# A change to a kernel

A Trainium2 kernel in raw Bass. Each change is traced through the code before it is run; then its result is given, and at the end why.

## The inputs

From the reference program:

~~~python
kernel_name = 'mk_seq_preln_d1_jaxref_r8_23dd58'
~~~

The reference program's inputs, by name, type and shape:

~~~text
L0_attn_hidden: float32 [8, 512, 128]
L0_attn_w_norm_in: float32 [128]
L0_attn_w_in_proj: float32 [128, 1544]
L0_attn_conv_w: float32 [256, 1, 4]
L0_attn_conv_b: float32 [256]
L0_attn_w_dt: float32 [8, 256]
L0_attn_b_dt: float32 [256]
L0_attn_A_log: float32 [8]
L0_attn_D: float32 [8]
L0_attn_w_norm_out: float32 [256]
L0_attn_w_out_proj: float32 [256, 128]
L0_ffn_gate_w: float32 [128, 4]
L0_ffn_gate_b: float32 [4]
L0_ffn_sw1: float32 [2, 128, 512]
L0_ffn_sb1: float32 [2, 512]
L0_ffn_sw2: float32 [2, 512, 128]
L0_ffn_sb2: float32 [2, 128]
L0_ffn_rw1: float32 [4, 128, 512]
L0_ffn_rb1: float32 [4, 512]
L0_ffn_rw2: float32 [4, 512, 128]
L0_ffn_rb2: float32 [4, 128]
~~~

## The kernel

This version passes the check below. Parts that the changes do not touch are left out, as marked.

~~~python
from contextlib import ExitStack
import numpy as np
import concourse.bass as bass
from concourse import mybir
ALU = mybir.AluOpType
ACT = mybir.ActivationFunctionType
AX_X = mybir.AxisListType.X
F32 = mybir.dt.float32
F32R = mybir.dt.float32r
BF16 = mybir.dt.bfloat16
P = 128
NCH = 4
SEQ = NCH * P
DI = 256
NB = DI // P
NH = 8
NP = NH // 2
HD = DI // NH
NS = 64
NG = 6
NE = 4
NF = 4
# ... lines 23 to 26 left out
CHUNKS_FROM = 12
# ... lines 28 to 32 left out
def nth(s, per, k):
    if isinstance(s, int) and s * per + k <= 0:
        return None
    return s * per + k
def is_seq(s, n):
    return isinstance(s, int) and s == n
def build(nc, a, out):
    n_seq = a["hidden"].shape[0]
    x_dram = a["hidden"].rearrange("s (c p) d -> s p c d", p=P)
    out_dram = out.rearrange("s (c p) d -> s p c d", p=P)
    with ExitStack() as ctx:
        def sb(name, shape, dt=F32):
            return ctx.enter_context(nc.sbuf_tensor(name, shape, dt))
        def sem(name):
            return ctx.enter_context(nc.semaphore(name))
        bank = [ctx.enter_context(nc.psum_tensor(f"bank{i}", [P, 512], F32)) for i in range(8)]
        HID = bank[0:2]
# ... lines 50 to 67 stand in the diff
        BT = sb("BT", [P, NP, SEQ])
        CT = sb("CT", [P, NP, SEQ])
        w_raw = CT[:].rearrange("p n t -> p (n t)")[:, 0:1544]
# ... lines 71 to 77 left out
        b2r = cols[:, 26:30]
# ... lines 79 to 101 left out
        def late_part(n):
            used[0] += n
            return late[:, used[0] - n:used[0]]
# ... lines 105 to 120 left out
        cv = sb("cv", [P, NB, SEQ])
        xs = sb("xs", [P, NCH, DI])
        szT = sb("szT", [P, NB, SEQ])
# ... lines 124 to 141 stand in the diff
        sq = sb("sq", [P, NB, SEQ])
# ... lines 143 to 156 left out
        gexp = sb("gexp", [P, NCH, NE])
        gsum = sb("gsum", [P, NCH])
        gw_n = sb("gw_n", [P, NCH, NE])
# ... lines 160 to 171 stand in the diff
        term = late_part(SEQ)
# ... lines 173 to 178 stand in the diff
        cols_psum, cols_set, wdt_col_set, wdtT_psum, wdtT_set = (sem(n) for n in ("cols_psum", "cols_set", "wdt_col_set", "wdtT_psum", "wdtT_set"))
        wdt_psum, wh_set, wdth_set, weights_set = (sem(n) for n in ("wdt_psum", "wh_set", "wdth_set", "weights_set"))
        a_exp_set, a_neg_set, b2_set, w_out_set = (sem(n) for n in ("a_exp_set", "a_neg_set", "b2_set", "w_out_set"))
        gfold_psum, gfold_set, gwh_set, gwl_set = (sem(n) for n in ("gfold_psum", "gfold_set", "gwh_set", "gwl_set"))
# ... lines 183 to 199 left out
        c_ready = sem("c_ready")
        c2_ready = sem("c2_ready")
# ... lines 202 to 207 left out
        dt_log = sem("dt_log")
# ... lines 209 to 222 stand in the diff
        btok_ready = sem("btok_ready")
        g_psum = sem("g_psum")
        mg_ready = sem("mg_ready")
        xw_ready = sem("xw_ready")
        y_psum = sem("y_psum")
        s_psum = sem("s_psum")
        state_step = sem("state_step")
        y_steps = sem("y_steps")
# ... lines 231 to 249 left out
        gate_steps = sem("gate_steps")
# ... lines 251 to 258 stand in the diff
        second_done = sem("second_done")
        shared_ready = sem("shared_ready")
        term_ready = sem("term_ready")
        acc_ready = sem("acc_ready")
        outT_psum = sem("outT_psum")
        out_ready = sem("out_ready")
        out_stored = sem("out_stored")
# ... lines 266 to 268 left out
        def bodies(eng, opening, body):
            opening()
            body(1, 0, None)
            body(2, 1, 0)
            with eng.Fori(3, n_seq - 1) as s:
                body(s, s - 1, s - 2)
            body(n_seq - 1, n_seq - 2, n_seq - 3)
            body(None, n_seq - 1, n_seq - 2)
            body(None, None, n_seq - 1)
# ... lines 278 to 280 left out
        def at(k):
            return slice(k * P, (k + 1) * P)
        @block.sync
        def _(sp_eng):
# ... lines 285 to 297 left out
            for h in range(NH):
                q, b = h % 4, h // 4
# ... lines 300 to 313 stand in the diff
            mm = nc.tensor.matmul
            def split(dst, stat_h, stat_l, mov_h, mov_l):
                mm(dst, stat_h, mov_l, start=True, stop=False)
                mm(dst, stat_l, mov_h, start=False, stop=False)
                return mm(dst, stat_h, mov_h, start=False, stop=True)
            def keep_busy(dst, n):
                for _ in range(n):
                    mm(dst[:], w1h[:, 0, 0:P], w1h[:, 1, :], start=True, stop=True)
            def keep_busy_early(n):
                for _ in range(n):
# ... lines 324 to 330 stand in the diff
                ins.then_inc(hnT_psum, 1)
            def proj(s, j):
                dst = MAIN[j % 4 if j > 1 else 1]
                if j == 1 and is_seq(s, 0):
                    dst = MAIN[0]
# ... lines 336 to 339 left out
                if j == 1 and not is_seq(s, 0):
                    pe.wait_ge(xpad_ready, nth(s, 2, 1))
# ... lines 342 to 348 stand in the diff
                    pe.wait_ge(xpad_ready, nth(s, 2, 2))
# ... lines 350 to 353 left out
                if j >= 10:
                    dst = MAIN[j - 10]
# ... lines 356 to 370 left out
            def x_tokens(s, i):
# ... lines 372 to 374 left out
                for j in range(2):
                    for b in range(NB):
                        ins = nc.tensor.transpose(MAIN[2 + i][:, at(2 * j + b)], yT[:, b, at(2 * i + j)], ident[:])
                ins.then_inc(xtok_psum, 1)
            def lcs(s, prev, older):
                if older is not None:
                    pe.wait_ge(out_ready, nth(older, 1, 1))
# ... lines 382 to 428 stand in the diff
                    for hf in range(2):
                        q = slice(NS * hf, NS * hf + NS)
# ... lines 431 to 443 stand in the diff
                    for n in range(NP):
                        ins = mm(MAIN[1][:, n * 64:(n + 1) * 64], btok[:, at(n)], xw[:, n, :, :].rearrange("p t d -> p (t d)"),
# ... lines 446 to 452 stand in the diff
                        for k in range(2):
                            n = 2 * b + k
                            mm(MAIN[0][64 * k:64 * k + 64, at(b)], state[:, (c - 1) % 2, n, :], CTe[:, n, :], start=True, stop=False)
                    if b == 0:
                        pe.wait_ge(mg_ready, nth(s, 8, 2 * c + 2))
                    for q in range(4):
                        h = 4 * b + q
                        ins = mm(MAIN[0][HD * q:HD * q + HD, at(b)], xs[:, c, h * HD:(h + 1) * HD], mg[:, h % 2, h // 2, :],
                                 start=c == 0, stop=True)
# ... lines 462 to 468 stand in the diff
                if c == NCH - 1:
                    ins.then_inc(ssq_psum, 1)
            def out_projection(s, c):
                if c == 0:
                    pe.wait_ge(mg_ready, nth(s, 8, 8))
# ... lines 474 to 478 left out
            def f_transposes(s, prev):
                for c in range(NCH):
                    pe.wait_ge(fn_ready, nth(prev, 4, c + 1))
                    ins = nc.tensor.transpose(TR[:, at(c)], fn[:, c, :], ident[:])
                ins.then_inc(fT_psum, 1)
            def gate(prev):
                pe.wait_ge(fTl_ready, nth(prev, 1, 1))
                for c in range(NCH):
                    ins = split(TR[:, c * NE:(c + 1) * NE], fTh[:, at(c)], fTl[:, at(c)], gwh[:], gwl[:])
                ins.then_inc(gate_psum, 1)
# ... lines 489 to 506 stand in the diff
                g, k = divmod(b, NF)
# ... lines 508 to 511 left out
                split(HID[b % 2][:], w1h[:, g, at(k)], w1l[:, g, at(k)], fTh[:], fTl[:]).then_inc(hid_psum, 1)
            def second(prev, b):
# ... lines 514 to 525 left out
                if is_seq(prev, 0) and b == 0:
                    pe.wait_ge(w2l_set, NG)
                mm(FOUT[:], w2h[:, g, k, :], act_l[:, r, :], start=begins, stop=False)
# ... lines 529 to 535 stand in the diff
            def fold_weights(g):
# ... lines 537 to 557 left out
            def scan_part(s, prev, older, i):
                if i == 2:
                    proj(s, 2)
                    proj(s, 3)
                if i == 3:
                    proj(s, 4)
                if i == 4:
                    proj(s, 5)
                    proj(s, 6)
                    proj(s, 7)
                if i in (5, 6):
                    proj(s, i + 3)
                    x_tokens(s, i - 5)
                if i == 7:
                    proj(s, 10)
                    proj(s, 11)
                if i in (8, 9):
# ... lines 575 to 593 stand in the diff
                        if c == NCH - 2 and not is_seq(s, n_seq - 1):
                            hn_transposes(s + 1)
            def body(s, prev, older):
                for i in range(NBLK):
                    if s is None and prev is not None and 0 < i <= LATE:
                        keep_busy(MAIN[0], 4)
                    if is_seq(s, 1) and i in (0, 1, 3):
                        keep_busy(FOUT, 4)
# ... lines 602 to 617 stand in the diff
                        first(*new)
                    if prev is not None and i == LATE - 1:
                        f_transposes(s, prev)
                    if old := block_at(i - LAG, prev, older):
                        second(*old)
                if prev is not None:
                    second(prev, NBLK - LATE - 2)
                    second(prev, NBLK - LATE - 1)
                if s is not None:
                    scan_end(s)
# ... lines 628 to 634 left out
            def opening():
# ... lines 636 to 657 left out
                lcs(0, None, None)
# ... lines 659 to 675 stand in the diff
                    if c == 0:
# ... lines 677 to 684 left out
        def _(act):
# ... lines 686 to 719 left out
            def softplus(s):
# ... lines 721 to 723 left out
                nc.scalar.activation(sp[:], sp[:], ACT.Ln, bias=1.0).then_inc(dt_log, 1)
            def gate_exps(prev):
                act.wait_ge(gate_logits, nth(prev, 2, 2))
                nc.scalar.activation(gexp[:], lg[:], ACT.Exp).then_inc(gate_exp, 1)
# ... lines 728 to 741 stand in the diff
                    act.wait_ge(second_done, v)
                nc.scalar.activation(act_h[:, b % RING, :], HID[b % 2][:], ACT.Relu).then_inc(act_h_ready, 1)
            def keep_x1(prev, older):
                if older is not None:
                    act.wait_ge(out_ready, nth(older, 1, 1))
                act.wait_ge(x1_ready, nth(prev, 4, 4))
                nc.scalar.copy(x1_kept[:], x1).then_inc(x1_kept_ready, 1)
            def shared_out(prev):
# ... lines 750 to 752 left out
                nc.scalar.activation(acc, FOUT[:], ACT.Identity, bias=b2sum[:], scale=0.5).then_inc(shared_ready, 1)
# ... lines 754 to 776 stand in the diff
                    act.wait_ge(ssq_psum, v)
                nc.scalar.activation(sq[:, :, at(c)], yT[:, :, at(c)], ACT.Square).then_inc(sq_ready, 1)
            def scan_part(s, i):
                if i == 2:
                    nc.scalar.preload_act_table_set("silu_and_others")
                if i in (3, 4):
                    silu_z(s, i - 3)
                    silu_x(s, i - 3)
                if i == 4:
                    b_copy(s, 0)
                    b_copy(s, 1)
                if i in (5, 6):
                    b_copy(s, i - 3)
                    xs_copy(s, i - 5)
                if i in (7, 8, 9):
                    c_copy(s, i - 6)
                if i == 9:
                    chunk_decays(s)
                if i >= CHUNKS_FROM:
                    c, step = divmod(i - CHUNKS_FROM, 3)
                    if step == 0:
                        decays(s, c)
                    if step == 1:
                        if c > 0:
                            squares(s, c - 1)
                        if c < NCH - 1:
                            growth(s, c + 1)
                        elif not is_seq(s, n_seq - 1):
                            x_copy(s + 1, 0)
                    if step == 2 and c == NCH - 2 and not is_seq(s, n_seq - 1):
                        hT(s + 1)
            def body(s, prev, older):
# ... lines 809 to 817 stand in the diff
                        keep_x1(prev, older)
                    if new := block_at(i, prev, older):
                        relu(*new)
                    if s is not None and i == 4:
                        nc.scalar.preload_act_table_set("natural_log_exp_and_others")
                        softplus(s)
                    if prev is not None and i == 6:
                        gate_exps(prev)
                    if prev is not None and i == 7 + LATE + LAG:
                        shared_out(prev)
                if s is not None:
                    scan_end(s)
# ... lines 830 to 892 left out
        def _(dve):
# ... lines 894 to 964 left out
            def dt_decay(s):
                dve.wait_ge(dt_log, nth(s, 1, 1))
                v_.tensor_tensor(dtv[:], dtv[:], sp[:], ALU.max).then_inc(dt_steps, 1)
# ... lines 968 to 992 stand in the diff
            def attend(s, c, step):
                if step == 1:
                    for hf in range(2):
                        dve.wait_ge(g_psum, nth(s, 8, 2 * c + hf + 1))
# ... lines 997 to 1009 stand in the diff
                        dve.wait_ge(s_psum, nth(s, 3, c + 1))
                        own = MAIN[1][:, 0:256].rearrange("p (n d) -> p n d", n=NP)
# ... lines 1012 to 1057 left out
            def logits(prev):
# ... lines 1059 to 1061 left out
                dve.wait_ge(gate_logits, nth(prev, 2, 1))
# ... lines 1063 to 1069 stand in the diff
                v_.reciprocal(gsum[:], gsum[:]).then_inc(gate_steps, 1)
                step(2)
                v_.tensor_tensor(gw_n[:], gexp[:], gsum[:].unsqueeze(2).to_broadcast([P, NCH, NE]), ALU.mult).then_inc(gate_steps, 1)
# ... lines 1073 to 1078 left out
                v_.tensor_tensor(level[:].rearrange("p c e j -> p c (e j)"), level[:].rearrange("p c e j -> p c (e j)"),
                                 lower[:].rearrange("p e j -> p (e j)").unsqueeze(1).to_broadcast([P, NCH, NE * NE]),
                                 ALU.mult).then_inc(gate_steps, 1)
                step(6)
                v_.tensor_tensor(above[:], above[:], level[:], ALU.max).then_inc(gate_steps, 1)
# ... lines 1084 to 1096 stand in the diff
                v_.scalar_tensor_tensor(act_l[:, r, :], HID[b % 2][:], 0.0, f(act_h[:, r, :]), ALU.max, ALU.subtract)\
# ... lines 1098 to 1107 stand in the diff
                if (v := nth(prev, 16, 0)) is not None:
                    dve.wait_ge(out_stored, v)
                v_.tensor_tensor(out_t.rearrange("p c d -> p (c d)"), TR[:], x1_kept[:].rearrange("p c d -> p (c d)"), ALU.add)\
                    .then_inc(out_ready, 1)
            def scan_part(s, i):
                last = is_seq(s, n_seq - 1)
                if i == 7:
# ... lines 1115 to 1124 stand in the diff
                    attend(s, *divmod(i - CHUNKS_FROM, 3))
                if i == 15 and not last:
                    norm1(s + 1)
                if i == 18 and not last:
                    norm1_apply(s + 1)
            def body(s, prev, older):
# ... lines 1131 to 1174 left out
            def opening():
# ... lines 1176 to 1196 left out
                dt_decay(0)
# ... lines 1198 to 1206 stand in the diff
                for i in range(CHUNKS_FROM, NBLK):
                    c, step = divmod(i - CHUNKS_FROM, 3)
# ... lines 1209 to 1222 left out
        def _(pool):
# ... lines 1224 to 1232 left out
            def opening():
                for t, v in ((ident, 0.0), (half, -0.5), (state, 0.0)):
                    g.memset(t[:], v).then_inc(zeros_set, 1)
                g.memset(xpad[:, :, 0:TAPS - 1], 0.0).then_inc(zeros_set, 1)
# ... lines 1237 to 1264 stand in the diff
                        weigh(0, c)
                        if c > 0:
                            grown(0, c)
                    if i == 16:
                        rsqrt1(1)
                    if step == 2 and c < NCH - 1:
                        w2_low(2 * c)
                        w2_low(2 * c + 1)
                rsqrt_y(0)
# ... lines 1274 to 1279 left out
            def grown(s, c):
                pool.wait_ge(grow_ready, nth(s, 3, c))
                if c == 1:
                    pool.wait_ge(c_ready, nth(s, 1, 1))
# ... lines 1284 to 1290 stand in the diff
                        pool.wait_ge(xs_ready, nth(s, 2, 2))
                    pool.wait_ge(decay_ready, nth(s, 8, 2 * c + hf + 1))
                    if c < NCH - 1:
# ... lines 1294 to 1303 stand in the diff
                if e == 0:
# ... lines 1305 to 1307 left out
                g.tensor_tensor(acc, acc, term, ALU.add).then_inc(acc_ready, 1)
            def body(s, prev, older):
                last = is_seq(s, n_seq - 1)
                if prev is not None:
                    rsqrt2(prev)
                if older is not None:
                    add_term(older, 3)
                for i in range(CHUNKS_FROM, NBLK):
                    c, step = divmod(i - CHUNKS_FROM, 3)
                    if s is not None and step == 0:
                        weigh(s, c)
                        if c > 0:
                            grown(s, c)
                    if s is not None and i == 16 and not last:
                        rsqrt1(s + 1)
                    if prev is not None and i in (15 + LAG, 19 + LAG):
                        add_term(prev, (i - 15 - LAG) // 4)
                if prev is not None:
                    add_term(prev, 2)
                if s is not None:
                    rsqrt_y(s)
# ... lines 1329 to 1331 left out
def kernel(**inputs):
# ... lines 1333 to 1337 left out
    for name in ["L0_attn_" + n for n in _INS] + ["L0_ffn_" + n for n in _FFN]:
        v = np.ascontiguousarray(inputs[name])
        arrays[name + "_dram"] = v
        args[name.split("_", 2)[2]] = nc.dram_tensor(name + "_dram", v.shape, _mybir.dt.from_np(v.dtype), kind="ExternalInput").ap()
    out = nc.dram_tensor("out_dram", inputs["L0_attn_hidden"].shape, _mybir.dt.float32, kind="ExternalOutput").ap()
# ... lines 1343 to 1345 left out
~~~

## The check

Each version is built for the chip and then run in the instruction-level simulator with its race detector on. The run must end, and the outputs must be finite and agree with the reference within bounds. A version can fail by a data race, a semaphore race, a deadlock, NaN or inf, wrong values, a read of memory that it has not written, or a refusal by the build. The simulator fills memory that was never written with NaN and refuses most reads of bytes that still belong to an earlier tile.

## Change 1, to the kernel above

~~~diff
--- before.py
+++ after.py
@@ -50,18 +50,13 @@
         FOUT = bank[2]
         TR = bank[3]
         MAIN = bank[4:8]
-        TR_BF = TR[:, 0:256].bitcast(BF16)
-        B2_BF = MAIN[2][:, 0:256].bitcast(BF16)
+        lc_dram = nc.dram_tensor("lc_rows", [P, P], F32, kind="Internal").ap()
+        gk_dram = nc.dram_tensor("gk_rows", [P, P], F32, kind="Internal").ap()
         ident = sb("ident", [P, P])
-        ident_bf = sb("ident_bf", [P, P], BF16)
         ones = sb("ones", [P, P])
         center = sb("center", [P, P])
         upto = sb("upto", [P, P])
         turn = sb("turn", [P, 2])
-        pick_head = sb("pick_head", [3 * NH, NH, P], BF16)
-        pick_expert = sb("pick_expert", [3 * NE, NE, P], BF16)
-        one_head = sb("one_head", [3 * NH, NH])
-        one_expert = sb("one_expert", [3 * NE, NE])
         lower = sb("lower", [P, NE, NE])
         carrier = sb("carrier", [P, RING + 1])
         half = sb("half", [P, 8])
@@ -124,18 +119,14 @@
         dtv = sb("dtv", [P, NCH, DI])
         sp = sb("sp", [P, NCH, DI])
         dsum = sb("dsum", [P, NCH * NH])
-        dta = sb("dta", [P, NCH * NH])
+        dta = sb("dta", [P, (NCH - 1) * NH + 32])
         lneg = sb("lneg", [P, NCH, NH])
-        tdx = sb("tdx", [P, NCH, NP])
-        rem1 = sb("rem1", [P, NCH, NH])
-        rem2 = sb("rem2", [P, NCH, NH])
-        lparts = sb("lparts", [P, NCH, 3, NH], BF16)
-        lT = sb("lT", [3 * NH, SEQ], BF16)
+        lcsT = sb("lcsT", [P, P])
         btok = sb("btok", [P, NP * P])
-        decay = sb("decay", [P, 2, NP, P])
+        seg = sb("seg", [P, 2, NH, P])
         mg = sb("mg", [P, 2, NP, P])
         xw = sb("xw", [P, NP, 2, HD])
-        grow = sb("grow", [P, NP, P])
+        grow = sb("grow", [P, 2, NP, P])
         CTe = sb("CTe", [P, NP, P])
         state = sb("state", [P, 2, NP, 2 * HD])
         state_m = sb("state_m", [P, NP, 2 * HD])
@@ -160,12 +151,9 @@
         above = sb("above", [P, NCH, NE, NE])
         level = sb("level", [P, NCH, NE, NE])
         rank = sb("rank", [P, NCH * NE])
-        kept = sb("kept", [P, NCH, NE])
-        grem1 = sb("grem1", [P, NCH, NE])
-        grem2 = sb("grem2", [P, NCH, NE])
-        gparts = sb("gparts", [P, NCH, 3, NE], BF16)
-        gT = sb("gT", [3 * NE, SEQ], BF16)
-        wbc = late_part(NE * SEQ).rearrange("p (e t) -> p e t", e=NE)
+        kept = sb("kept", [P, (NCH - 1) * NE + 32])
+        gT = sb("gT", [P, P])
+        wbc = late_part(NE * SEQ).rearrange("p (c e t) -> p c e t", c=NCH, e=NE)
         act_h = sb("act_h", [P, RING, SEQ], F32R)
         act_l = sb("act_l", [P, RING, SEQ], F32R)
         acc = late_part(SEQ)
@@ -173,6 +161,8 @@
         out_t = late_part(NCH * P).rearrange("p (c d) -> p c d", c=NCH)
         def f(ap):
             return ap.bitcast(F32)
+        def decay(c):
+            return seg[:, c % 2].rearrange("p (n t) l -> p t n l", t=2)
         rows_in, wn_in_in, win_in, wdt_in, small_in, d_in = (sem(n) for n in ("rows_in", "wn_in_in", "win_in", "wdt_in", "small_in", "d_in"))
         bdt_in, alog_in, conv_in, wf1_in, wf2_in = (sem(n) for n in ("bdt_in", "alog_in", "conv_in", "wf1_in", "wf2_in"))
         zeros_set, tables_set = sem("zeros_set"), sem("tables_set")
@@ -209,14 +199,11 @@
         dt_steps = sem("dt_steps")
         lcs_psum = sem("lcs_psum")
         lneg_ready = sem("lneg_ready")
-        tdx_ready = sem("tdx_ready")
-        grow_psum = sem("grow_psum")
         grow_ready = sem("grow_ready")
         cte_ready = sem("cte_ready")
-        lpart_steps = sem("lpart_steps")
-        lT_psum = sem("lT_psum")
         lT_ready = sem("lT_ready")
-        seg_psum = sem("seg_psum")
+        lc_written = sem("lc_written")
+        seg_in = [sem("seg_even_in"), sem("seg_odd_in")]
         decay_ready = sem("decay_ready")
         decay_masked = sem("decay_masked")
         btok_psum = sem("btok_psum")
@@ -251,8 +238,8 @@
         gate_kept = sem("gate_kept")
         gT_psum = sem("gT_psum")
         gT_ready = sem("gT_ready")
-        wbc_psum = sem("wbc_psum")
-        wbc_ready = sem("wbc_ready")
+        gk_written = sem("gk_written")
+        wbc_in = sem("wbc_in")
         hid_psum = sem("hid_psum")
         act_h_ready = sem("act_h_ready")
         act_l_ready = sem("act_l_ready")
@@ -300,14 +287,50 @@
                 sp_eng.dma_start(d_col[q * HD:(q + 1) * HD, b:b + 1], a["D"][h:h + 1].partition_broadcast(HD)).then_inc(d_in, 16)
             def opening():
                 body(0, None, None)
+            def segments(s, c):
+                sp_eng.dma_start(seg[:, c % 2].rearrange("p h l -> p (h l)"),
+                                 lc_dram[32 * c:32 * c + NH, :].rearrange("h l -> (h l)").partition_broadcast(P)).then_inc(seg_in[c % 2], 16)
             def body(s, prev, older):
+                if older is not None:
+                    sp_eng.wait_ge(out_ready, nth(older, 1, 1))
+                    sp_eng.dma_start(out_dram[older], out_t).then_inc(out_stored, 16)
+                if s is not None:
+                    if (v := nth(s, 32, 0)) is not None:
+                        sp_eng.wait_ge(seg_in[0], v)
+                        sp_eng.wait_ge(seg_in[1], v)
+                    sp_eng.wait_ge(lT_ready, nth(s, 1, 1))
+                    sp_eng.dma_start(lc_dram, lcsT[:]).then_inc(lc_written, 16)
+                    if (v := nth(s, 8, 0)) is not None:
+                        sp_eng.wait_ge(mg_ready, v)
+                        sp_eng.wait_ge(xw_ready, nth(s, 6, 0))
+                    sp_eng.wait_ge(lc_written, nth(s, 16, 16))
+                    segments(s, 0)
+                    segments(s, 1)
+                if prev is not None:
+                    if (v := nth(prev, 16, 0)) is not None:
+                        sp_eng.wait_ge(wbc_in, v)
+                    sp_eng.wait_ge(gT_ready, nth(prev, 1, 1))
+                    sp_eng.dma_start(gk_dram, gT[:]).then_inc(gk_written, 16)
                 if s is not None and not is_seq(s, n_seq - 1):
                     sp_eng.wait_ge(xr_ready, nth(s, 4, 4))
                     sp_eng.dma_start(x_in[:], x_dram[s + 1]).then_inc(x_loaded, 16)
-                if older is not None:
-                    sp_eng.wait_ge(out_ready, nth(older, 1, 1))
-                    sp_eng.dma_start(out_dram[older], out_t).then_inc(out_stored, 16)
-            bodies(sp_eng, opening, body)
+                if prev is not None:
+                    if (v := nth(prev, 4, 0)) is not None:
+                        sp_eng.wait_ge(term_ready, v)
+                    sp_eng.wait_ge(gk_written, nth(prev, 16, 16))
+                    sp_eng.dma_start(wbc.rearrange("p c e t -> p c (e t)"),
+                                     gk_dram.rearrange("(c q) t -> c q t", c=NCH)[:, 0:NE, :].rearrange("c e t -> c (e t)").partition_broadcast(P))\
+                        .then_inc(wbc_in, 16)
+                if s is not None:
+                    for c in (2, 3):
+                        sp_eng.wait_ge(mg_ready, nth(s, 8, 2 * c - 2))
+                        sp_eng.wait_ge(xw_ready, nth(s, 6, 2 * c - 2))
+                        segments(s, c)
+            opening()
+            for s in range(1, n_seq):
+                body(s, s - 1, s - 2 if s > 1 else None)
+            body(None, n_seq - 1, n_seq - 2)
+            body(None, None, n_seq - 1)
             sp_eng.wait_ge(out_stored, 16 * n_seq)
         @block.tensor
         def _(pe):
@@ -324,7 +347,7 @@
                     mm(FOUT[:, 0:P], ident[:], ident[:], start=True, stop=True)
             def hn_transposes(s):
                 if (v := nth(s, 3, 0)) is not None:
-                    pe.wait_ge(grow_ready, v)
+                    pe.wait_ge(btok_ready, v)
                 for c in range(NCH):
                     pe.wait_ge(hn_ready, nth(s, 4, c + 1))
                     ins = nc.tensor.transpose(TR[:, at(c)], hn[:, c, :], ident[:])
@@ -342,7 +365,7 @@
                 if j == 4 and (v := nth(s, 8, 0)) is not None:
                     pe.wait_ge(y_steps, v)
                 if j == 0 and (v := nth(s, 8, 0)) is not None:
-                    pe.wait_ge(decay_ready, v)
+                    pe.wait_ge(state_step, v)
                 if j == 2 and (v := nth(s, 4, 0)) is not None:
                     pe.wait_ge(x1_ready, v)
                 if j in (4, 5):
@@ -382,47 +405,30 @@
                 elif prev is not None:
                     pe.wait_ge(gate_logits, nth(prev, 2, 2))
                 if is_seq(s, 0):
-                    pe.wait_ge(tables_set, 13)
+                    pe.wait_ge(tables_set, 4)
                 pe.wait_ge(dt_steps, nth(s, 3, 3))
                 sums = FOUT if is_seq(s, 0) else TR
-                mm(sums[:, 0:32], upto[:], dta[:], start=True, stop=True)
-                mm(sums[:, 32:64], ones[:], dta[:], start=True, stop=True).then_inc(lcs_psum, 1)
-            def l_transposes(s):
-                pe.wait_ge(tdx_ready, nth(s, 2, 2))
-                pe.wait_ge(lpart_steps, nth(s, 5, 5))
-                if is_seq(s, 0):
-                    pe.wait_ge(gfold_set, 1)
-                for c in range(NCH):
-                    ins = nc.tensor.transpose(TR_BF[0:3 * NH, at(c)], lparts[:, c, :, :].rearrange("p a h -> p (a h)"), ident_bf[:])
-                ins.then_inc(lT_psum, 1)
-            def segments(s, c):
-                for hf in range(2):
-                    dst = MAIN[hf]
-                    if c == 0 and hf == 0:
-                        pe.wait_ge(lT_ready, nth(s, 1, 1))
-                        pe.wait_ge(c_ready, nth(s, 1, 1))
-                        pe.wait_ge(c2_ready, nth(s, 3, 1))
-                    if c > 0 and hf == 0:
-                        pe.wait_ge(y_steps, nth(s, 8, 2 * c))
-                    if c > 0 and hf == 1:
-                        pe.wait_ge(state_step, nth(s, 8, (2, 5, 8)[c - 1]))
-                    for n in range(NP):
-                        ins = mm(dst[:, at(n)], pick_head[:, 2 * n + hf, :], lT[:, at(c)], start=True, stop=True)
-                    ins.then_inc(seg_psum, 1)
+                mm(sums[:, 0:32], upto[:], dta[:, 0:32], start=True, stop=True)
+                for c in range(NCH):
+                    ins = mm(sums[32 * c:32 * c + 32, P:2 * P], dta[:, c * NH:c * NH + 32], upto[:], start=True, stop=True)
+                ins.then_inc(lcs_psum, 1)
             def b_tokens(s, c):
                 if c == 0:
-                    pe.wait_ge(lT_ready, nth(s, 1, 1))
+                    pe.wait_ge(lneg_ready, nth(s, 1, 1))
                     pe.wait_ge(b_ready, nth(s, 4, 4))
+                    if is_seq(s, 0):
+                        pe.wait_ge(gfold_set, 1)
                 else:
-                    pe.wait_ge(grow_ready, nth(s, 3, c))
+                    pe.wait_ge(btok_ready, nth(s, 3, c))
                 for n in range(NP):
                     ins = nc.tensor.transpose(TR[:, at(n)], BT[:, n, at(c)], ident[:])
                 ins.then_inc(btok_psum, 1)
             def gram(s, c, prev):
                 if c == 0:
+                    pe.wait_ge(c_ready, nth(s, 1, 1))
                     pe.wait_ge(c2_ready, nth(s, 3, 3))
                     if prev is not None:
-                        pe.wait_ge(wbc_ready, nth(prev, 4, 4))
+                        pe.wait_ge(gT_ready, nth(prev, 1, 1))
                 else:
                     pe.wait_ge(mg_ready, nth(s, 8, 2 * c))
                 for n in range(NP):
@@ -431,13 +437,9 @@
                         ins = mm(MAIN[2 + hf][:, at(n)], BT[q, n, at(c)], CT[q, n, at(c)], start=True, stop=True)
                         if n == NP - 1:
                             ins.then_inc(g_psum, 1)
-            def growth_rows(s, c):
-                pe.wait_ge(btok_ready, nth(s, 3, c))
-                for n in range(NP):
-                    ins = mm(TR[:, at(n)], pick_head[:].rearrange("r h l -> r (h l)")[:, 2 * n * P + NS:2 * n * P + NS + P], lT[:, at(c)], start=True, stop=True)
-                ins.then_inc(grow_psum, 1)
             def y_product(s, c):
-                pe.wait_ge(decay_ready, nth(s, 8, 2 * c + 2))
+                if c > 0:
+                    pe.wait_ge(state_step, nth(s, 8, (2, 5, 8)[c - 1]))
                 if c < NCH - 1:
                     pe.wait_ge(btok_ready, nth(s, 3, c + 1))
                     pe.wait_ge(xw_ready, nth(s, 6, 2 * c + 2))
@@ -446,7 +448,7 @@
                                  start=True, stop=True)
                     ins.then_inc(s_psum, 1)
                 if c > 0:
-                    pe.wait_ge(state_step, nth(s, 8, (2, 5, 8)[c - 1]))
+                    pe.wait_ge(y_steps, nth(s, 8, 2 * c))
                     pe.wait_ge(cte_ready, nth(s, 3, c))
                 for b in range(NB):
                     if c > 0:
@@ -462,7 +464,7 @@
                 ins.then_inc(y_psum, 1)
             def sum_squares(s, c):
                 if c == 0 and is_seq(s, n_seq - 1):
-                    pe.wait_ge(grow_ready, nth(s, 3, 3))
+                    pe.wait_ge(btok_ready, nth(s, 3, 3))
                 pe.wait_ge(sq_ready, nth(s, 4, c + 1))
                 for b in range(NB):
                     ins = mm(TR[:, c:c + 1], sq[:, b, at(c)], ones[:, 0:1], start=(b == 0), stop=(b == NB - 1))
@@ -489,18 +491,10 @@
             def g_transposes(s, prev):
                 if s is not None:
                     pe.wait_ge(c2_ready, nth(s, 3, 2))
-                pe.wait_ge(gate_steps, nth(prev, 13, 13))
-                for c in range(NCH):
-                    ins = nc.tensor.transpose(B2_BF[0:3 * NE, at(c)], gparts[:, c, :, :].rearrange("p a h -> p (a h)"), ident_bf[:])
+                pe.wait_ge(gate_kept, nth(prev, 1, 1))
+                for c in range(NCH):
+                    ins = mm(MAIN[2][32 * c:32 * c + 32, 0:P], kept[:, c * NE:c * NE + 32], ident[:], start=True, stop=True)
                 ins.then_inc(gT_psum, 1)
-            def weight_rows(s, prev, e):
-                if e == 0:
-                    pe.wait_ge(gT_ready, nth(prev, 1, 1))
-                if e == 0 and s is not None:
-                    pe.wait_ge(c2_ready, nth(s, 3, 3))
-                if e >= 2:
-                    pe.wait_ge(wbc_ready, nth(prev, 4, e - 1))
-                mm(MAIN[3 - e % 2][:], pick_expert[:, e, :], gT[:], start=True, stop=True).then_inc(wbc_psum, 1)
             def first(prev, b):
                 if is_seq(prev, 0) and b == 0:
                     pe.wait_ge(w1l_set, NG)
@@ -529,7 +523,7 @@
                 mm(FOUT[:], w2l[:, g, k, :], act_h[:, r, :], start=False, stop=False)
                 mm(FOUT[:], w2h[:, g, k, :], act_h[:, r, :], start=False, stop=ends).then_inc(second_done, 1)
             def fold_gate():
-                pe.wait_ge(tables_set, 5)
+                pe.wait_ge(tables_set, 4)
                 pe.wait_ge(small_in, 3 * 16)
                 pe.wait_ge(hTl_ready, 1)
                 mm(TR[:, 0:NE], center[:], gw[:], start=True, stop=True).then_inc(gfold_psum, 1)
@@ -575,19 +569,13 @@
                     proj(s, i + 4)
                 if i == 9:
                     lcs(s, prev, older)
-                if i == 10:
-                    l_transposes(s)
                 if i >= CHUNKS_FROM:
                     c, step = divmod(i - CHUNKS_FROM, 3)
-                    if step == 0:
-                        segments(s, c)
-                        if c < NCH - 1:
-                            b_tokens(s, c)
+                    if step == 0 and c < NCH - 1:
+                        b_tokens(s, c)
                     if step == 1:
                         gram(s, c, prev)
-                        if c < NCH - 1:
-                            growth_rows(s, c + 1)
-                        elif not is_seq(s, n_seq - 1):
+                        if c == NCH - 1 and not is_seq(s, n_seq - 1):
                             proj(s + 1, 0)
                     if step == 2:
                         y_product(s, c)
@@ -602,16 +590,11 @@
                     if prev is not None:
                         if i == 5:
                             gate(prev)
-                    if s is not None and i != CHUNKS_FROM:
+                    if s is not None:
                         scan_part(s, prev, older, i)
                     if prev is not None:
                         if i == 10:
                             g_transposes(s, prev)
-                        if i in (11, 12):
-                            weight_rows(s, prev, 2 * i - 22)
-                            weight_rows(s, prev, 2 * i - 21)
-                    if s is not None and i == CHUNKS_FROM:
-                        scan_part(s, prev, older, i)
                     if older is not None and i == 7:
                         out_transposes(prev, older)
                     if new := block_at(i, prev, older):
@@ -659,17 +642,13 @@
                 proj(0, 10)
                 proj(0, 11)
                 proj(0, 12)
-                l_transposes(0)
                 proj(0, 13)
                 for c in range(NCH):
-                    segments(0, c)
                     if c < NCH - 1:
                         b_tokens(0, c)
                     gram(0, c, None)
                     fold_weights((1, 3, 4, 5)[c])
-                    if c < NCH - 1:
-                        growth_rows(0, c + 1)
-                    else:
+                    if c == NCH - 1:
                         proj(1, 0)
                     fold_bias((1, 2, 4, 5)[c])
                     y_product(0, c)
@@ -728,14 +707,10 @@
             def chunk_decays(s):
                 act.wait_ge(lcs_psum, nth(s, 1, 1))
                 sums = FOUT if is_seq(s, 0) else TR
+                if (v := nth(s, 16, 0)) is not None:
+                    act.wait_ge(lc_written, v)
+                nc.scalar.copy(lcsT[:], sums[:, P:2 * P]).then_inc(lT_ready, 1)
                 nc.scalar.mul(lneg[:].rearrange("p c h -> p (c h)"), sums[:, 0:32], -1.0).then_inc(lneg_ready, 1)
-                tot = sums[:, 32:64].rearrange("p (c n t) -> p c n t", n=NP, t=2)
-                for t in range(2):
-                    q = slice(64 * t, 64 * t + 64)
-                    nc.scalar.activation(tdx[q, :, :], tot[q, :, :, t], ACT.Exp).then_inc(tdx_ready, 1)
-            def weight_copy(prev, e):
-                act.wait_ge(wbc_psum, nth(prev, 4, e + 1))
-                nc.scalar.copy(wbc[:, e, :], MAIN[3 - e % 2][:]).then_inc(wbc_ready, 1)
             def relu(prev, b):
                 act.wait_ge(hid_psum, nth(prev, NBLK, b + 1))
                 if (v := nth(prev, NBLK, b + 1 - RING)) is not None:
@@ -754,23 +729,25 @@
             def decays(s, c):
                 if c == 0:
                     act.wait_ge(lneg_ready, nth(s, 1, 1))
+                act.wait_ge(seg_in[c % 2], nth(s, 32, 16 * (c // 2) + 16))
                 for hf in range(2):
-                    act.wait_ge(seg_psum, nth(s, 8, 2 * c + hf + 1))
-                    if hf == 0 and (v := nth(s, 8, 2 * c)) is not None:
-                        act.wait_ge(mg_ready, v)
-                    if c > 0 and hf == 0:
-                        act.wait_ge(xw_ready, nth(s, 6, 2 * c))
                     for n in range(NP):
-                        ins = nc.scalar.activation(decay[:, hf, n, :], MAIN[hf][:, at(n)], ACT.Exp, bias=lneg[:, c, 2 * n + hf:2 * n + hf + 1])
+                        ins = nc.scalar.activation(decay(c)[:, hf, n, :], decay(c)[:, hf, n, :], ACT.Exp,
+                                                   bias=lneg[:, c, 2 * n + hf:2 * n + hf + 1])
                     ins.then_inc(decay_ready, 1)
                 if c < NCH - 1:
                     act.wait_ge(btok_psum, nth(s, 3, c + 1))
                     nc.scalar.copy(btok[:], TR[:]).then_inc(btok_ready, 1)
             def growth(s, c):
-                act.wait_ge(grow_psum, nth(s, 3, c))
+                act.wait_ge(seg_in[c % 2], nth(s, 32, 16 * (c // 2) + 16))
                 if (v := nth(s, 3, c - 1)) is not None:
                     act.wait_ge(cte_ready, v)
-                nc.scalar.activation(grow[:].rearrange("p n l -> p (n l)"), TR[:], ACT.Exp).then_inc(grow_ready, 1)
+                if (v := nth(s, 8, 3 if c == 3 else 0)) is not None:
+                    act.wait_ge(state_step, v)
+                for t in range(2):
+                    q = slice(NS * t, NS * t + NS)
+                    ins = nc.scalar.activation(grow[q, c % 2], decay(c)[q, t], ACT.Exp)
+                ins.then_inc(grow_ready, 1)
             def squares(s, c):
                 act.wait_ge(yz_ready, nth(s, 4, c + 1))
                 if c == 0 and (v := nth(s, 1, 0)) is not None:
@@ -809,9 +786,6 @@
                 for i in range(NBLK):
                     if prev is not None and i == LATE - 1:
                         fT(prev)
-                    if prev is not None and i in (11, 12):
-                        weight_copy(prev, 2 * i - 22)
-                        weight_copy(prev, 2 * i - 21)
                     if s is not None:
                         scan_part(s, i)
                     if prev is not None and i == 9:
@@ -968,25 +942,8 @@
                 dve.wait_ge(dt_steps, nth(s, 3, 1))
                 v_.tensor_reduce(dsum[:], dtv[:].rearrange("p c (h d) -> p (c h) d", d=HD), AX_X, ALU.add).then_inc(dt_steps, 1)
                 dve.wait_ge(dt_steps, nth(s, 3, 2))
-                v_.tensor_tensor(dta[:].rearrange("p (c h) -> p c h", h=NH), dsum[:].rearrange("p (c h) -> p c h", h=NH),
+                v_.tensor_tensor(dta[:, 0:NCH * NH].rearrange("p (c h) -> p c h", h=NH), dsum[:].rearrange("p (c h) -> p c h", h=NH),
                                  a_neg[:].unsqueeze(1).to_broadcast([P, NCH, NH]), ALU.mult).then_inc(dt_steps, 1)
-            def three_parts(src, parts, r1, r2, steps, s, per, first):
-                v_.tensor_copy(parts[:, :, 0, :], src).then_inc(steps, 1)
-                dve.wait_ge(steps, nth(s, per, first + 1))
-                v_.tensor_tensor(r1[:], src, parts[:, :, 0, :], ALU.subtract).then_inc(steps, 1)
-                dve.wait_ge(steps, nth(s, per, first + 2))
-                v_.tensor_copy(parts[:, :, 1, :], r1[:]).then_inc(steps, 1)
-                dve.wait_ge(steps, nth(s, per, first + 3))
-                v_.tensor_tensor(r2[:], r1[:], parts[:, :, 1, :], ALU.subtract).then_inc(steps, 1)
-                dve.wait_ge(steps, nth(s, per, first + 4))
-                v_.tensor_copy(parts[:, :, 2, :], r2[:]).then_inc(steps, 1)
-            def l_parts(s):
-                dve.wait_ge(tdx_ready, nth(s, 2, 2))
-                sums = FOUT if is_seq(s, 0) else TR
-                three_parts(sums[:, 0:32].rearrange("p (c h) -> p c h", h=NH), lparts, rem1, rem2, lpart_steps, s, 5, 0)
-            def lT_copy(s):
-                dve.wait_ge(lT_psum, nth(s, 1, 1))
-                v_.tensor_copy(lT[:], TR_BF[0:3 * NH, :]).then_inc(lT_ready, 1)
             def c_copy(s, b):
                 dve.wait_ge(proj_psum, made(s, b + 10))
                 v_.tensor_copy(CT[:, b, :], MAIN[b][:]).then_inc(c_ready, 1)
@@ -997,13 +954,14 @@
                         dve.wait_ge(decay_masked, nth(s, 8, 2 * c + hf + 1))
                         if hf == 0 and (v := nth(s, 4, c)) is not None:
                             dve.wait_ge(y_psum, v)
-                        v_.tensor_tensor(mg[:, hf, :, :].rearrange("p n l -> p (n l)"), MAIN[2 + hf][:],
-                                         decay[:, hf, :, :].rearrange("p n l -> p (n l)"), ALU.mult).then_inc(mg_ready, 1)
+                        v_.tensor_tensor(mg[:, hf], MAIN[2 + hf][:].rearrange("p (n l) -> p n l", n=NP), decay(c)[:, hf], ALU.mult)\
+                            .then_inc(mg_ready, 1)
                 if step == 2:
                     if c < NCH - 1:
                         first = (0, 2, 5)[c]
                         if c > 0:
-                            v_.tensor_tensor(state_m[:], state[:, (c - 1) % 2], tdx[:, c, :].unsqueeze(2).to_broadcast([P, NP, 2 * HD]),
+                            dve.wait_ge(grow_ready, nth(s, 3, c))
+                            v_.tensor_tensor(state_m[:], state[:, (c - 1) % 2], grow[:, c % 2, :, P - 1:P].to_broadcast([P, NP, 2 * HD]),
                                              ALU.mult).then_inc(state_step, 1)
                             dve.wait_ge(state_step, nth(s, 8, first + 1))
                             first += 1
@@ -1063,7 +1021,7 @@
                 v_.tensor_tensor(lg[:], raw, gmax[:].unsqueeze(2).to_broadcast([P, NCH, NE]), ALU.subtract).then_inc(gate_logits, 1)
             def top_two(prev):
                 def step(k):
-                    dve.wait_ge(gate_steps, nth(prev, 13, k))
+                    dve.wait_ge(gate_steps, nth(prev, 8, k))
                 dve.wait_ge(gate_exp, nth(prev, 1, 1))
                 v_.tensor_reduce(gsum[:], gexp[:], AX_X, ALU.add).then_inc(gate_steps, 1)
                 step(1)
@@ -1084,13 +1042,13 @@
                 step(7)
                 v_.tensor_reduce(rank[:], above[:].rearrange("p c e j -> p (c e) j"), AX_X, ALU.add).then_inc(gate_steps, 1)
                 step(8)
-                v_.scalar_tensor_tensor(kept[:].rearrange("p c e -> p (c e)"), rank[:], 1.5, gw_n[:].rearrange("p c e -> p (c e)"),
+                v_.scalar_tensor_tensor(kept[:, 0:NCH * NE], rank[:], 1.5, gw_n[:].rearrange("p c e -> p (c e)"),
                                         ALU.is_lt, ALU.mult).then_inc(gate_kept, 1)
-                dve.wait_ge(gate_kept, nth(prev, 1, 1))
-                three_parts(kept[:], gparts, grem1, grem2, gate_steps, prev, 13, 8)
             def gT_copy(prev):
                 dve.wait_ge(gT_psum, nth(prev, 1, 1))
-                v_.tensor_copy(gT[:], B2_BF[0:3 * NE, :]).then_inc(gT_ready, 1)
+                if (v := nth(prev, 16, 0)) is not None:
+                    dve.wait_ge(gk_written, v)
+                v_.tensor_copy(gT[:], MAIN[2][:, 0:P]).then_inc(gT_ready, 1)
             def act_low(prev, b):
                 r = b % RING
                 dve.wait_ge(act_h_ready, nth(prev, NBLK, b + 1))
@@ -1098,10 +1056,11 @@
                     .then_inc(act_l_ready, 1)
             def routed_out(prev, e):
                 dve.wait_ge(second_done, nth(prev, NBLK, 12 + 4 * e))
-                dve.wait_ge(wbc_ready, nth(prev, 4, 4))
+                dve.wait_ge(wbc_in, nth(prev, 16, 16))
                 if (v := nth(prev, 4, e)) is not None:
                     dve.wait_ge(acc_ready, v)
-                v_.scalar_tensor_tensor(term, FOUT[:], b2r[:, e:e + 1], wbc[:, e, :], ALU.add, ALU.mult).then_inc(term_ready, 1)
+                v_.scalar_tensor_tensor(term.rearrange("p (c t) -> p c t", c=NCH), FOUT[:].rearrange("p (c t) -> p c t", c=NCH),
+                                        b2r[:, e:e + 1], wbc[:, :, e, :], ALU.add, ALU.mult).then_inc(term_ready, 1)
             def store(prev):
                 dve.wait_ge(x1_kept_ready, nth(prev, 1, 1))
                 dve.wait_ge(outT_psum, nth(prev, 1, 1))
@@ -1115,10 +1074,6 @@
                     c_copy(s, 0)
                 if i == 6:
                     dt_decay(s)
-                if i == 9:
-                    l_parts(s)
-                if i == 10:
-                    lT_copy(s)
                 if i == 11:
                     residual(s)
                 if i >= CHUNKS_FROM:
@@ -1198,9 +1153,7 @@
                 xs_copy(0, 0)
                 xs_copy(0, 1)
                 gate_sums()
-                l_parts(0)
                 c_copy(0, 0)
-                lT_copy(0)
                 residual(0)
                 split_small()
                 dve.wait_ge(d_in, 8 * 16)
@@ -1237,28 +1190,16 @@
                 pool.wait_ge(zeros_set, 4)
                 g.affine_select(out=ident[:], in_=ident[:], pattern=[[-1, P]], compare_op=ALU.not_equal, fill=1.0, base=0,
                                 channel_multiplier=1).then_inc(tables_set, 1)
-                for t, v in ((ident_bf, 0.0), (ones, 1.0), (upto, 1.0), (turn, 0.0), (one_head, 0.0),
-                             (one_expert, 0.0), (lower, 1.0), (center, -1.0 / P)):
-                    g.memset(t[:], v).then_inc(zeros_set, 1)
+                for t, v in ((ones[:], 1.0), (upto[:], 1.0), (turn[:], 0.0), (lower[:], 1.0), (center[:], -1.0 / P), (dta[:, NCH * NH:], 0.0), (kept[:, NCH * NE:], 0.0)):
+                    g.memset(t, v).then_inc(zeros_set, 1)
                 rsqrt1(0)
-                pool.wait_ge(zeros_set, 12)
-                g.affine_select(out=ident_bf[:], in_=ident_bf[:], pattern=[[-1, P]], compare_op=ALU.not_equal, fill=1.0, base=0,
-                                channel_multiplier=1).then_inc(tables_set, 1)
+                pool.wait_ge(zeros_set, 11)
                 g.affine_select(out=upto[:], in_=upto[:], pattern=[[1, P]], compare_op=ALU.is_ge, fill=0.0, base=0,
                                 channel_multiplier=-1).then_inc(tables_set, 1)
                 g.affine_select(out=lower[:], in_=lower[:], pattern=[[1, NE], [-1, NE]], compare_op=ALU.is_gt, fill=0.0, base=0,
                                 channel_multiplier=0).then_inc(tables_set, 1)
                 g.affine_select(out=center[:], in_=center[:], pattern=[[-1, P]], compare_op=ALU.not_equal, fill=1.0 - 1.0 / P, base=0,
                                 channel_multiplier=1).then_inc(tables_set, 1)
-                k = 5
-                for t, n in ((one_head, NH), (one_expert, NE)):
-                    for part in range(3):
-                        g.affine_select(out=t[:], in_=t[:], pattern=[[-1, n]], compare_op=ALU.not_equal, fill=1.0,
-                                        base=-part * n, channel_multiplier=1).then_inc(tables_set, 1)
-                        k += 1
-                        pool.wait_ge(tables_set, k)
-                g.tensor_copy(pick_head[:], one_head[:].unsqueeze(2).to_broadcast([3 * NH, NH, P])).then_inc(tables_set, 1)
-                g.tensor_copy(pick_expert[:], one_expert[:].unsqueeze(2).to_broadcast([3 * NE, NE, P])).then_inc(tables_set, 1)
                 for i in range(CHUNKS_FROM, NBLK):
                     c, step = divmod(i - CHUNKS_FROM, 3)
                     if step == 0:
@@ -1284,7 +1225,7 @@
                     pool.wait_ge(c2_ready, nth(s, 3, 3))
                 if (v := nth(s, 4, c)) is not None:
                     pool.wait_ge(y_psum, v)
-                g.tensor_tensor(CTe[:], CT[:, :, at(c)], grow[:], ALU.mult).then_inc(cte_ready, 1)
+                g.tensor_tensor(CTe[:], CT[:, :, at(c)], grow[:, c % 2], ALU.mult).then_inc(cte_ready, 1)
             def weigh(s, c):
                 for hf in range(2):
                     if c == 0 and hf == 0:
@@ -1294,10 +1235,10 @@
                         if hf == 0 and (v := nth(s, 3, c)) is not None:
                             pool.wait_ge(s_psum, v)
                         g.tensor_tensor(xw[:, :, hf, :], xs[:, c, :].rearrange("p (n t d) -> p n t d", n=NP, t=2)[:, :, hf, :],
-                                        decay[:, hf, :, P - 1:P].to_broadcast([P, NP, HD]), ALU.mult).then_inc(xw_ready, 1)
+                                        decay(c)[:, hf, :, P - 1:P].to_broadcast([P, NP, HD]), ALU.mult).then_inc(xw_ready, 1)
                     else:
                         g.tensor_tensor(turn[:, hf:hf + 1], xs[:, c, 0:1], half[:, 0:1], ALU.mult)
-                    g.affine_select(out=decay[:, hf, :, 0:P - 1], in_=decay[:, hf, :, 0:P - 1], pattern=[[0, NP], [1, P - 1]],
+                    g.affine_select(out=decay(c)[:, hf, :, 0:P - 1], in_=decay(c)[:, hf, :, 0:P - 1], pattern=[[0, NP], [1, P - 1]],
                                     compare_op=ALU.is_ge, fill=0.0, base=0, channel_multiplier=-1).then_inc(decay_masked, 1)
             def add_term(prev, e):
                 pool.wait_ge(term_ready, nth(prev, 4, e + 1))
~~~

### Trace

1. Hunks in order.
 - Tables: the bf16 PSUM views, `ident_bf`, `pick_*` and `one_*` go; DRAM `lc_dram` and `gk_dram` come.
 - Buffers: `dta` widens to 56 columns, `kept` to 44; `lcsT` and `seg` are new; `grow` gets two slots; `gT` becomes fp32 [128,128]; `wbc` becomes (c e t); `decay(c)` is a view of `seg`.
 - Semaphores: `lc_written`, `seg_in[2]`, `gk_written`, `wbc_in` replace the PSUM handshakes.
 - SP: four kinds of DMA, loop unrolled. PE: `lcs`, `g_transposes` rewritten; `segments`, `growth_rows`, `weight_rows` dropped; waits changed on banks TR, MAIN[0..3].
 - ACT: `chunk_decays`, `decays`, `growth`. DVE: part splitting dropped; `state_m`, `gT_copy`, `routed_out` changed. Pool: memsets, tables, `CTe`, `weigh`.

2. Set-up counts. Can `tables_set >= 4` be met, and does it cover the padding? `zeros_set` gets 3 + 1 from the opening and 7 from the new list, so 11, as the wait says. `tables_set` gets ident, upto, lower, center: 4. The last three issue after `zeros_set` 11, so PE, waiting for 4, sees `dta[:, 32:56]` and `kept[:, 16:44]` zeroed. Hidden waits on these two semaphores cannot be checked.

3. Shapes of `lcs`. Slices `dta[:, c*NH:c*NH+32]` are 0:32, 8:40, 16:48, 24:56; the width is 24+32 = 56. Output partitions 32c are legal column tiles (0/32/64/96). Row 32c+h becomes the sum over p<=l of dta, since `upto` keeps l-p>=0. Together the four cover 128 rows, so `copy(lcsT, sums[:, P:2*P])` reads nothing unwritten. Every matmul has `start=True` and is complete by itself; a cleared bit in the bank harms no open accumulation, by the zero-region rule of the Trainium skill's PSUM page.

4. Reuse of `dta` without `l_parts`. DVE rewrites it in `dt_decay(s)` after `dt_log`, which ACT's `softplus(s)` raises after `chunk_decays(s-1)` has waited for `lcs_psum`. Ordered.

5. DRAM `lc_dram` and `lcsT`. At s=0 there is no earlier reader. At s=1 SP waits for both `seg_in` at 32, all four broadcasts of s=0. ACT waits for `lc_written >= 16s` before rewriting `lcsT`. `segments` waits for `lc_written` 16s+16, the full count. The source is 8 rows × 128 = 1024 values, equal to `seg`'s slot.

6. `seg` slot reuse. Chunk 2 refills slot 0 after `mg_ready` 8s+2 and `xw_ready` 6s+2: DVE's and Pool's reads of chunk 0. The mask's write precedes `mg` through `decay_masked`. Chunk 3 uses 8s+4 and 6s+4. The next sequence waits for 8s and 6s. Chunk 3's Pool branch reads no decay into `xw`, and its mask is covered by `mg`. On each `seg_in`, a second DMA issues only after the first one's value was consumed: no mixed increments.

7. Does in-place `Exp` spoil `growth`, which needs the raw rows? In the body, `growth(s, c+1)` is at step 1 of chunk c, `decays(s, c+1)` three blocks later; ACT is strict FIFO. The hidden ACT opening had the same constraint before: old `decays(c)` waited for `b_tokens(c)`, which waited for `grow_ready` c. So growth preceded it there too.

8. View indices. `"p (n t) l -> p t n l"` gives head 2n+hf, matching bias column 2n+hf. Growth takes t=0 on partitions 0:64 and t=1 on 64:128, the layout of old `tdx[q, ...]`. Column 127 of `grow` is the exponential of the chunk total, which `state_m` needs; DVE now waits for `grow_ready` 3s+c.

9. `grow` slots. Growth(3) overwrites slot 1, read by `CTe` of chunk 1 and `state_m` of chunk 1. It waits for `cte_ready` 3s+2 and `state_step` 8s+3; state steps run 2,3,3 and the third is exactly that `state_m`. Growth(2) follows the previous sequence's chunk 2 through `state_step` 8s. Closed.

10. TR. `b_tokens(s,0)` waits for `lneg_ready`, issued after the `lcsT` copy on ACT. For s=0, sums sit in FOUT and the `gfold_set` wait moved here. Later `b_tokens`, `hn_transposes` and the last `sum_squares` wait for `btok_ready`, now TR's last reader in a chunk. `btok` itself: its copy waits for `btok_psum`, whose transposes follow the previous state matmuls on PE, and matmuls complete in program order.

11. MAIN[0] and MAIN[1]. Chunk 0's products follow `gram`, which waits for `c_ready` and `c2_ready` 3s+3, so the projections are copied out. Chunks 1..3 wait for `state_step` 2,5,8 before MAIN[1] and `y_steps` 2c before MAIN[0]. `proj(s+1,0)` goes to MAIN[1] after `state_step` 8(s+1), the last read of it. No collision found.

12. Gate path. `kept` slices end at 12+32 = 44. Output row 32c+e, column t is `kept[t, 4c+e]`. MAIN[2] is free at `c2_ready` 3s+2; `gram` waits for `gT_ready`. The DRAM view `(c q) t` with q 0:4 lands as `wbc[:, c, e, t]`, and `routed_out` reads `[:, :, e, :]` against FOUT as (c t): consistent.

13. Gate reuse. `gT` waits for `gk_written` 16prev; the store waits for `wbc_in` 16prev; the refill of `wbc` waits for `term_ready` 4prev, all four earlier reads. `wbc` lies in `late`, whose alias is not printed. The first DMA follows `gT_ready`, PE's block 10 and, through `c2_ready`, ACT up to block 8 of the same body, so the opening on ACT, DVE and PE is behind it.

14. Does SP's order deadlock? Body s waits in turn for `out_ready(older)` (PE transposes at block 7), `lT_ready(s)` (9), `gT_ready(prev)` (after 10), `xr_ready` (residual, 11), `term_ready` for older (`routed_out` for expert 3, in DVE's block 5), then chunk 0's `mg`. PE's `lcs` also waits for `out_ready(older)`, so the first two agree. Chunk 0 and 1 rows are sent before any later wait. ACT's growth(2) needs chunk 2's DMA, which, behind the body's earlier waits, needs chunk 0's `mg` and `xw`. In the tail bodies `s` is None and those waits vanish. No cycle.

15. Space. Added: seg over decay 4096, grow 2048, lcsT 512, small pads about 210 bytes. Removed: about 5.6 KiB of tables and parts. Net growth is a little over 1 KiB; the total cannot be formed. DMA touches only SBUF and DRAM, Pool only SBUF.

16. Weighing. No fault follows from the printed lines. The riskiest access is the refill of `seg` by DMA beside three engines; `sp_eng.wait_ge(mg_ready, nth(s, 8, 2 * c - 2))` with the matching `xw_ready` wait closes it. Remaining doubt lies in unprinted waits, the `late` alias and the space total. The forecast is a pass.

Verdict before the run: it passes the check (chance of passing: 80 in 100).

### Result

The version failed with a data race.

~~~text
RaceCondition: Single-core race (core 0)
WRITE(seg) without proper synchronization with prior op READ(seg) which is Activation instruction #48, but this WRITE is only synchronized with Activation instructions through #35.
Prior Instruction I-3026 : ACT Activation wait:S[seg_odd_in]>=16 out=[dt.float32@grow_set+512:[[1024, 64], [1, 512]]] in=[dt.float32@seg_set+1024:[[2048, 64], [256, 4], [1, 128]], 0, 1, 0] func=ActivationFunctionType.Exp 
Current Instruction I-3032 : ACT Activation wait:S[seg_odd_in]>=16 out=[dt.float32@seg_set+1024:[[2048, 128], [1, 128]]] in=[dt.float32@seg_set+1024:[[2048, 128], [1, 128]], dt.float32@lneg_set+8:[[32, 128], [1, 1]], 1, 0] func=ActivationFunctionType.Exp 
~~~

## Trying a fix

The message pairs two ACT instructions. I-3026, the prior one, is the `t = 0` half of `growth(0, 1)`: it reads `seg_set+1024`, the odd slot, into `grow_set+512`. I-3032, the current one, is the first in-place `Exp` of `decays(0, 1)`, which writes `seg_set+1024`. The read is ACT #48, yet the write is ordered only behind ACT through #35. Both wait only for `seg_odd_in` at 16, which orders them after the DMA, not after each other. Step 7 of the trace took queue order for enough. The change set this off with `activation(decay(c)[:, hf, n, :], decay(c)[:, hf, n, :], ...)`; the old read and write used different memories. A repair can make `decays` wait for its chunk's `grow_ready`, for chunks 1, 2 and 3 alike; one wait in `decays` covers them all.

~~~diff
--- before.py
+++ after.py
@@ -731,4 +731,6 @@
                     act.wait_ge(lneg_ready, nth(s, 1, 1))
                 act.wait_ge(seg_in[c % 2], nth(s, 32, 16 * (c // 2) + 16))
+                if c > 0:
+                    act.wait_ge(grow_ready, nth(s, 3, c))
                 for hf in range(2):
                     for n in range(NP):
~~~

`growth(s, c)` raises `grow_ready` to 3s+c on its second activation, which completes after the first, so the wait covers both reads before any in-place write. The increment stands earlier in ACT's own stream, so no cycle arises, and the message shows that order in the opening too. No count or buffer changes. What remains is a second fault that this one hid, in left-out waits or in the `late` alias under `wbc`. A pass is the likelier outcome. Chance of passing: 80 in 100.

The patched version passed the check.

The run confirms the cause: with this one wait the version passes in the simulator; it was not run on a chip. The patch cures the fault for chunks 1, 2 and 3, and the change stays whole. It also holds the `hf` 0 writes for the `t` 1 read, which touches other heads. No other place needs mending.

## Why change 1 failed

The deciding rule, from the message, is that this check wants a read by ACT to be known complete before ACT itself overwrites the bytes through another view. The Trainium skill's PSUM page calls ScalarE's queue strict FIFO, and its ScalarE page says that back-to-back ACTIVATEs overlap. Harm on a chip is unclear and was not run. Before the change, `growth` read `TR` and wrote `grow`, while `decays` read `MAIN[hf]` and wrote `decay`.

The trace in hindsight. Step 7 asked the right question about the right pair and closed it wrongly with "ACT is strict FIFO". It looked for no semaphore. The gap is also two blocks, not three: for c=0, block 13 to block 15. Its argument about the opening also leaves out chunk 3, since `decays` waits for `btok_psum` only under `if c < NCH - 1:`.

The printed code showed the need. `decays` already holds `act.wait_ge(lneg_ready, ...)` for a value that ACT itself wrote, and DVE waits for its own `state_step` inside `attend`. Listing the waits of `decays` leaves only `lneg_ready` and `seg_in` before the overwrite, and neither follows `growth`.

Step 16 named the DMA refill of `seg` as the riskiest access; the in-place activation was the unguarded one. The state steps in step 9 and the net growth in step 15 hold. The patched version leaves both as they were.

To carry over. When a change makes an activation write a buffer that an earlier activation of the same engine reads through another view, as here, look for a wait or an explicit drain that proves the earlier one complete, the wait on its own semaphore or on one whose increment is ordered after it; queue order alone does not satisfy this check.
